# A change to a kernel

A Trainium2 kernel in raw Bass. Each change is traced through the code before it is run; then its result is given, and at the end why.

## The inputs

From the reference program:

~~~python
kernel_name = 'mk_macaron_d2_jaxref_r8_595ff7'
~~~

The reference program's inputs, by name, type and shape:

~~~text
L0_attn_x: float32 [4, 1024, 128]
L0_attn_Wq: float32 [128, 128]
L0_attn_Wk: float32 [128, 128]
L0_attn_Wv: float32 [128, 128]
L0_attn_Wo: float32 [128, 128]
L0_attn_norm_w: float32 [128]
L0_ffn_Wg: float32 [128, 8]
L0_ffn_W1: float32 [8, 128, 256]
L0_ffn_W2: float32 [8, 256, 128]
L1_attn_key_in: float32 [256, 4, 128]
L1_attn_value_in: float32 [256, 4, 128]
L1_attn_ln_g: float32 [128]
L1_attn_ln_b: float32 [128]
L1_attn_Wu: float32 [256, 128]
L1_attn_bu: float32 [256]
L1_attn_Wv: float32 [256, 128]
L1_attn_bv: float32 [256]
L1_attn_Wb: float32 [128, 128]
L1_attn_bb: float32 [128]
L1_attn_qqw: float32 [128]
L1_attn_qqb: float32 [128]
L1_attn_qkw: float32 [128]
L1_attn_qkb: float32 [128]
L1_attn_lqw: float32 [128]
L1_attn_lqb: float32 [128]
L1_attn_lkw: float32 [128]
L1_attn_lkb: float32 [128]
L1_attn_Wo: float32 [128, 256]
L1_attn_bo: float32 [128]
L1_attn_w_rel: float32 [127]
L1_ffn_Wr: float32 [8, 128]
L1_ffn_W1: float32 [8, 128, 512]
L1_ffn_b1: float32 [8, 512]
L1_ffn_W2: float32 [8, 512, 128]
L1_ffn_b2: float32 [8, 128]
~~~

## The kernel

This version passes the check below. Parts that the changes do not touch are left out, as marked.

~~~python
from contextlib import ExitStack
import concourse.bass as bass
from concourse import mybir
F32 = mybir.dt.float32
BF16 = mybir.dt.bfloat16
F16 = mybir.dt.float16
I32 = mybir.dt.int32
ALU = mybir.AluOpType
ACT = mybir.ActivationFunctionType
AX = mybir.AxisListType.X
ds = bass.ds
P = 128
# ... lines 13 to 16 left out
C_STRICT = 256
C_BACK = C_STRICT + 64
# ... lines 19 to 23 left out
def program(nc, d, out):
    B, L, D = d["x"].shape
    T = B * L
# ... lines 27 to 36 left out
    with ctx:
# ... lines 38 to 64 left out
        arena = sb("arena", [P, 11520])
# ... lines 66 to 69 left out
        strict, back = (consts[:, i:i + P // 2].bitcast(BF16) for i in (C_STRICT, C_BACK))
# ... lines 71 to 123 left out
        UNITS = T // P + E
        PAIRS = {k: HALVES[k] * UNITS // 2 for k in HALVES}
        SLOT_TILES = {k: 2 * n for k, n in PAIRS.items()}
        BODY = 8
        YRING = 4
        TOK = 16
# ... lines 130 to 146 left out
        assert UNITS % BODY == 0
        starts = sb("starts", [1, 2, UNITS])
        tcmp = {k: rt[0:1, 2:5, :].rearrange("p a b -> p (a b)")[:, 0:h * UNITS * E]
                .rearrange("p (h t e) -> p h t e", h=h, e=E) for k, h in HALVES.items()}
        tsum = {k: rt[0:1, 5, 0:2 * h * UNITS].rearrange("p (a h t) -> p a h t", a=2, h=h) for k, h in HALVES.items()}
        pair_e = sb("pair_e", [1, 2 * UNITS // BODY], I32)
# ... lines 153 to 183 left out
        def load_w2(sp):
            sp.wait_ge(*ln0.at("turned", NS))
            sp.wait_ge(*moe0.at("xrow", 16 * B))
# ... lines 187 to 367 left out
        def ln_tensor(pe, s, after, early=None):
# ... lines 369 to 392 left out
        def ln_scalar(act, s, after=None, behind=None, early=None):
            def norms(i):
                for g, (a, b) in enumerate(s["groups"]):
# ... lines 396 to 431 left out
                        behind(i)
                return [lambda i=i: rows(i) for i in range(NS)]
            norms(0)
            following = [a // TPS for a, b in s["groups"]] if s["halves"] else []
            for i in range(NS):
                if i + 1 < NS and i + 1 not in following:
                    norms(i + 1)
                evict(i)
                if i + 1 in following:
                    norms(i + 1)
            if after is not None:
                after(NS - 2)
                after(NS - 1)
        warm_sem = sem("table_warm")
        warmed = [0]
        def warm(act, function):
            warmed[0] += 1
            c = warmed[0]
            nc.scalar.activation(eps[:, c:c + 1], eps[:, 0:1], function).then_inc(warm_sem, 1)
        R_P, R_GRID, R_KEPT, R_V, R_W, R_INC, R_A, R_B, R_C, R_D, R_K1 = range(11)
        def v3(i):
            return rt[:, i, :].rearrange("p (t e) -> p t e", e=E)
        def over_e(a):
            return a.unsqueeze(2).to_broadcast([P, NT, E])
        def over_t(a):
            return a.unsqueeze(1).to_broadcast([P, NT, E])
        QUAD = 4
        FLIGHT = 4
        RINGS = dict(xT=2, act=2, low=2, down=4, y=2)
        RING = 2
        SEARCH = 15
        GROUP = NT // B
        ROUND = 12582912.0
        loaded = [sem(f"loaded{b}") for b in range(B)]
        gathered = [sem(f"gathered{k}") for k in range(BODY)]
        ystored = [sem(f"ystored{k}") for k in range(YRING)]
        brought = [sem(f"brought{k}") for k in range(TOK)]
        GATHERED, YSTORED, BROUGHT = ([[0] for i in range(n)] for n in (BODY, YRING, TOK))
        xdram, ydram = {}, {}
        def tiles_of(t):
            return 1 if t % (UNITS // 2) == UNITS // 2 - 1 else 2
        def gathered_by(s, t):
            return gathered[t % BODY], GATHERED[t % BODY][s["index"]] + \
# ... lines 475 to 481 stand in the diff
                mine = [t for t in range(PAIRS[k]) if t % BODY == i]
                GATHERED[i].append(GATHERED[i][-1] + sum(16 * tiles_of(t) for t in mine))
            for i in range(YRING):
                YSTORED[i].append(YSTORED[i][-1] + 16 * len(range(i, PAIRS[k], YRING)))
            for i in range(TOK):
                BROUGHT[i].append(BROUGHT[i][-1] + 16 * len(range(i, k * NT, ring)) * (i < ring))
        xhl = arena[:, 0:4096].bitcast(BF16).rearrange("p (t c) -> p t c", c=2 * P)
        lo_hot = [arena[:, 4096 + 1024 * i:5120 + 1024 * i].bitcast(F16).rearrange("p (c t) -> p c t", t=PART)
                  for i in range(2)]
        hi_hot = arena[:, 6144:6144 + NSLOT * PART // 2].bitcast(F16).rearrange("p (c t) -> p c t", t=PART)
        hi_tok = [arena[:, 6784 + NSLOT * PART // 2 * i:6784 + NSLOT * PART // 2 * (i + 1)].bitcast(F16)
                  .rearrange("p (c t) -> p c t", t=PART) for i in range(2)]
        ysb = arena[:, 4096:4096 + YRING * W].rearrange("p (k j n) -> p k j n", k=YRING, j=2)
        ytok = rt[:, 0:8, :].rearrange("p a (k n) -> p (a k) n", n=P)
        def moe(stage, ln, index, FC, w1, w2, wr, bias, top2, order, lg=None, ahead=4, ring=TOK, back=None, amid=None):
            K, n = (2 if top2 else 1), SLOT_TILES[2 if top2 else 1]
            s = layer_sems("moe", dict(logits=1, exp=1, ptT=2 - K, count=(2 - K) * (SEARCH + 1), thr=2 - K,
                                       prefix=3 - K, placed=3, cols=2 - K, xrow=16 * B, cast=n // 2 * bias,
                                       xhi=(2 - K) * (n // 2), onehot=2 * K,
                                       inv=2 * K, idx=K, half=(K - 1) * NT, turned=n // 2, up=n // 2, gelu=n // 2 * bias, comb=NT,
                                       **{q: RINGS[q] + n // 2 for q in RINGS}))
            s["route"] = sem(f"{stage}_route")
            s.base["route"] = 0
# ... lines 505 to 510 stand in the diff
            def take(words):
                nonlocal o
                o += words
                return turned[:, o - words:o]
            rows = take(2 * BODY * P)
            s["xs"] = rows.rearrange("p (t c) -> p t c", c=P) if K == 1 else \
                rows.bitcast(BF16).rearrange("p (t c) -> p t c", c=2 * P)
            s["hh"], s["hl16"] = (take(2 * FC * W).bitcast(BF16).rearrange("p (k n) -> p k n", k=4) for i in range(2))
            s["h32"] = take(2 * FC * W).rearrange("p (k n) -> p k n", k=2)
            s["xT_t"] = rt[:, 6:8, :].bitcast(BF16)
            return s
        def moe_tensor(pe, s, weights=(), biases=False):
            FC, K, tiles = s["FC"], s["K"], s["tiles"]
            router = bank[6]
            if s["ln"] is not None:
                ln_tensor(pe, s["ln"], ln_logits(pe, s["ln"], s["wr"], K)).then_inc(s["logits"], 1)
            pe.wait_ge(ld["consts"], 16)
            if biases:
                gau_bias(pe)
            if not s["top2"]:
                pe.wait_ge(*s.at("route", s["mark"]["p"]))
                for k in range(2):
                    last = nc.tensor.transpose(bank[7][:, P * k:P * k + P], rt[:, R_P, P * k:P * k + P], ident)
                last.then_inc(s["ptT"], 1)
                for mark in s["mark"]["counts"]:
                    pe.wait_ge(*s.at("route", mark))
                    nc.tensor.matmul(bank[7][:, 256:260], same_expert, count_in, start=True, stop=True)\
                        .then_inc(s["count"], 1)
                pe.wait_ge(*s.at("route", s["mark"]["above"]))
                nc.tensor.matmul(bank[7][:, 256:257], same_expert, count_in[:, 0:1], start=True, stop=True)\
                    .then_inc(s["count"], 1)
                pe.wait_ge(*s.at("route", s["mark"]["goal"]))
                for k in range(2):
                    last = nc.tensor.transpose(bank[7][:, 260 + E * k:260 + E * k + E], thr_in[:, k, :], ident[0:E, 0:E])
                last.then_inc(s["thr"], 1)
                pe.wait_ge(*s.at("route", s["mark"]["ties"]))
                nc.tensor.matmul(router[:, 0:256], back, eqb, start=True, stop=False)
                nc.tensor.matmul(router[:, 0:256], ones_bf[:], inc, start=False, stop=True).then_inc(s["prefix"], 1)
            pe.wait_ge(*s.at("placed", 1))
            nc.tensor.matmul(within(K), strict, all_tiles(K), start=True, stop=True)
            nc.tensor.matmul(total(K), ones_bf[:], all_tiles(K), start=True, stop=True)\
                .then_inc(s["prefix"], 1)
            for q in range(2 * K):
                pe.wait_ge(*s.at("onehot", q + 1))
                for t in range(PART):
                    last = nc.tensor.matmul(by_slot[q // 2], lo_hot[q % 2][:, :, t], hi_tok[q % 2][:, 0:UNITS, t],
# ... lines 557 to 559 left out
            pairs = s["pairs"]
# ... lines 561 to 564 left out
            def packed(c):
                return pe.value_load(pair_e[0:1, ds(c, 1)], min_val=0, max_val=E ** BODY - 1)
            PER = 2
            def expert(packs, k):
                found = []
                for unit in range(PER * k, PER * k + PER):
                    e = (packs[unit // BODY] // E ** (unit % BODY)) % E
                    found.append((pe.snap(e * (FC * P)), pe.snap(e * P) if s["bias"] else None))
                return found
            def turn(t):
                k, js = t % BODY, js_of(t)
                pe.wait_ge(*gathered_by(s, t))
                pe.wait_ge(*s.at("xT", t + 1))
                if K == 1:
                    for j in js:
                        last = nc.tensor.transpose(bank[7 * (k % 2)][:, P * j:P * j + P], s["xs"][:, 2 * (k % BODY) + j], ident)
                else:
                    o = bank[7 * (k % 2)][:].bitcast(BF16)
                    for h in range(2):
                        for j in js:
                            last = nc.tensor.transpose(o[:, W * h + P * j:W * h + P * j + P],
                                                       s["xs"][:, 2 * (k % BODY) + j, P * h:P * h + P], ident_bf[:])
# ... lines 587 to 602 left out
            def down(t, e):
                k, r, js = t % BODY, t % 2, js_of(t)
# ... lines 605 to 620 left out
            def known(t):
                if len(packs) * BODY < PER * (t + 1):
# ... lines 623 to 631 left out
            for t in range(pairs):
                if t + 3 < pairs:
                    turn(t + 3)
                if t + 2 < pairs:
# ... lines 636 to 638 left out
        def moe_scalar(act, s, meanwhile=None, late=()):
            FC = s["FC"]
# ... lines 641 to 669 left out
            if s["bias"]:
                act.wait_ge(ld["consts2"], 64)
                for c in range(2 * s["pairs"] // BODY):
                    pack = act.value_load(pair_e[0:1, ds(c, 1)], min_val=0, max_val=E ** BODY - 1)
                    for k in range(BODY // 2):
                        biased(BODY // 2 * c + k, [act.snap((pack // E ** unit) % E * FC) for unit in (2 * k, 2 * k + 1)])
            else:
                for t in range(s["pairs"]):
                    plain(t, t % 4)
        within, total = (lambda K, i=i: bank[7][:, NMAX - i * E * HALVES[K]:NMAX - (i - 1) * E * HALVES[K]] for i in (2, 1))
        by_slot = bank[7][:, 0:UNITS], bank[5][:, 0:UNITS]
# ... lines 681 to 685 left out
        def moe_credits(dve, s):
            for i, (q, ring) in enumerate(RINGS.items()):
                nc.vector.memset(credit[:, 20 + i:21 + i], 0.0).then_inc(s[q], ring)
            for q, ring in RINGS.items():
                dve.wait_ge(*s.at(q, ring))
        def moe_vector(dve, s, early=None, late=None):
# ... lines 692 to 793 left out
            for h in range(H):
                g = slice(E * h, E * (h + 1))
                done(nc.vector.tensor_scalar(before[:, g], within(K)[:, g], float(P * UNITS * h - 1), None, ALU.add))
# ... lines 797 to 805 left out
            for k, pick in enumerate(picks):
# ... lines 807 to 815 left out
            def tokens(h):
                dve.wait_ge(*s.at("inv", 2 * h + 2))
                nc.vector.tensor_scalar(token[:, UNITS * h:UNITS * (h + 1)], by_slot[h], T / 2, None, ALU.add).then_inc(s["idx"], 1)
            for q in range(2 * K):
# ... lines 820 to 825 left out
                done(nc.vector.tensor_tensor(hi_hot[:, 0:UNITS], iota[:, UNITS * h:UNITS * (h + 1)],
                                             hi.to_broadcast([P, UNITS, PART]), ALU.is_equal))
                done(nc.vector.tensor_tensor(hi_tok[q % 2][:, 0:UNITS], hi_hot[:, 0:UNITS],
                                             token_no[K][:, part].unsqueeze(1).to_broadcast([P, UNITS, PART]), ALU.mult))
# ... lines 830 to 832 left out
            pairs = s["pairs"]
            compared, summed = tcmp[K], tsum[K]
            done(nc.vector.tensor_tensor(compared, starts[:, 1:2].unsqueeze(3).to_broadcast([1, H, UNITS, E]),
                                         end[0:1].rearrange("p (h e) -> p h e", h=H).unsqueeze(2)
                                         .to_broadcast([1, H, UNITS, E]), ALU.is_ge))
            done(nc.vector.tensor_reduce(summed[:, 0], compared, AX, ALU.add))
            done(nc.vector.tensor_scalar(summed[:, 1], summed[:, 0], float(E - 1), None, ALU.min))
            done(nc.vector.tensor_tensor(summed[:, 0], summed[:, 1], starts[:, 0:1].to_broadcast([1, H, UNITS]), ALU.mult))
            packed = summed[:, 1].rearrange("p h t -> p (h t)")[:, 0:H * UNITS // BODY]
            done(nc.vector.tensor_reduce(packed, summed[:, 0].rearrange("p h (c k) -> p (h c) k", k=BODY), AX, ALU.add))
            nc.vector.tensor_copy(pair_e[:, 0:H * UNITS // BODY], packed).then_inc(s["placed"], 2)
# ... lines 844 to 858 left out
            def copy_turned(t):
                k = t % BODY
# ... lines 861 to 875 left out
            def low(t):
                k, r = t % BODY, t % 2
                dve.wait_ge(*s.at("act", t + 1 + RING))
                if s["bias"]:
                    dve.wait_ge(*s.at("cast", t + 1))
                nc.vector.tensor_tensor(s["hl16"][:, k % 4], s["h32"][:, r], s["hh"][:, k % 4], ALU.subtract)\
                    .then_inc(s["low"], 1)
            def finish(t):
                k, turns = t % BODY, t // YRING
                dve.wait_ge(*s.at("down", t + 1 + RINGS["down"]))
                dve.wait_ge(ystored[k % YRING], YSTORED[k % YRING][s["index"]] + 16 * turns)
                nc.vector.tensor_copy(ysb[:, k % YRING], bank[5 + k % 2][:, 0:W].rearrange("p (j n) -> p j n", j=2))\
                    .then_inc(s["y"], 1)
            if early is not None:
                early(dve)
            copy_turned(0)
            copy_turned(1)
            cast(0)
            low(0)
            copy_turned(2)
            for t in range(pairs):
                if t + 1 < pairs:
                    cast(t + 1)
                if t + 3 < pairs:
                    copy_turned(t + 3)
                if t + 1 < pairs:
                    low(t + 1)
                finish(t)
                for i in s["amid"].get(t + 1, ()):
                    combine_one(dve, s, i)
            if late is not None:
                late(dve)
        def result(s, n):
            k, i = n // QUAD % s["K"], n % QUAD
            quad = n // (QUAD * s["K"])
            return s["order"][QUAD * quad + i], k, QUAD * quad + i
        def combine_one(dve, s, n):
            K, ring = s["K"], s["ring"]
            t, k, nth = result(s, n)
            dve.wait_ge(brought[n % ring], BROUGHT[n % ring][s["index"]] + 16 * (n // ring + 1))
            if k:
                dve.wait_ge(*s.at("half", nth + 1))
            at = place(K, t)
            nc.vector.scalar_tensor_tensor(x[:, t, :], ytok[:, n % ring], small[:, 3 + k, at:at + 1], x[:, t, :],
                                           ALU.mult, ALU.add).then_inc(s["comb" if k == K - 1 else "half"], 1)
# ... lines 921 to 926 stand in the diff
                    t, _, nth = result(s, n)
                    dve.wait_ge(*s.at("comb", nth + 1))
                    next_stats([t])
            if K == 2 and next_stats is not None:
                for i in range(QUAD * quad, QUAD * (quad + 1)):
                    dve.wait_ge(*s.at("comb", i + 1))
                    next_stats([s["order"][i]])
        def combine_all(dve, s, next_ln=None, last=None):
            if next_ln is None:
                for n in range(sum(len(a) for a in s["amid"].values()), s["K"] * NT):
                    combine_one(dve, s, n)
                return
            groups = next_ln["groups"]
            halves = ln_halves if next_ln["halves"] else ln_rows
            blocks = lambda g: halves(dve, next_ln, range(groups[g][0] // TPS, groups[g][1] // TPS))
            counted = 0
            def count(tiles):
                nonlocal counted
                ln_stats(next_ln, tiles)
                counted += len(tiles)
            def behind():
                for g, (a, b) in enumerate(groups[:-1]):
                    while counted < b:
                        yield
                    yield from moments_by_steps(dve, next_ln, g)
                    if 1 <= g < len(groups) - (1 if next_ln["rows"] else 2):
                        yield from blocks(g - 1)
            chain = behind()
            for quad in range(NT // QUAD):
                combine(dve, s, quad, count, chain)
            finish_steps(chain)
            lows = iter(()) if next_ln["rows"] else blocks(len(groups) - 3)
            for step, _ in enumerate(moments_by_steps(dve, next_ln, len(groups) - 1)):
                if step % 6 == 5:
                    next(lows, None)
            finish_steps(lows)
            if last is not None:
                last(dve)
            if not next_ln["rows"]:
                for g in (len(groups) - 2, len(groups) - 1):
                    finish_steps(blocks(g))
        def rows_sync(sp, s):
            rows = s["xdram"].rearrange("(t p) c -> p t c", p=P)
# ... lines 970 to 977 left out
        def moe_sync(sp, s):
            for t in range(s["pairs"]):
# ... lines 980 to 982 left out
        def moe_pool(pool, s, meanwhile=None):
# ... lines 984 to 988 left out
            for t in range(s["pairs"]):
                if t % (UNITS // 2) == 0:
                    pool.wait_ge(*s.at("idx", 1 + t // (UNITS // 2)))
                if t >= s["ahead"]:
                    pool.wait_ge(*s.at("turned", t - s["ahead"] + 1))
                for j in range(tiles_of(t)):
                    tile = 2 * t + j
                    nc.gpsimd.indirect_dma_start(
                        out=s["xs"][:, 2 * (t % BODY) + j], out_offset=None, in_=s["xdram"],
                        in_offset=bass.IndirectOffsetOnAxis(ap=token[:, tile:tile + 1], axis=0))\
                        .then_inc(gathered[t % BODY], 16)
                if t in s["amid"]:
                    if t == min(s["amid"]):
                        results_stored(pool, s, UNITS // 2)
                    for n in s["amid"][t]:
                        bring_one(pool, s, n)
            if meanwhile is not None:
                meanwhile(pool)
        def results_stored(pool, s, pairs):
            for r in range(YRING):
                pool.wait_ge(*stored_by(s, r, pairs))
        def bring_one(pool, s, n):
            K, ring, back = s["K"], s["ring"], s["back"]
            t, k, nth = result(s, n)
            if n >= back:
                pool.wait_ge(*s.at("comb" if k == K - 1 else "half", result(s, n - back)[2] + 1))
            at = place(K, t)
            nc.gpsimd.indirect_dma_start(
                out=ytok[:, n % ring], out_offset=None,
                in_=s["ydram"][0:P * UNITS] if K == 2 and at < PART else s["ydram"],
                in_offset=bass.IndirectOffsetOnAxis(ap=slot_i[:, k, at:at + 1], axis=0))\
                .then_inc(brought[n % ring], 16)
        def moe_bring_all(pool, s):
            left = list(range(sum(len(a) for a in s["amid"].values()), s["K"] * NT))
            half = left if not s["amid"] else [n for n in left if n < s["K"] * NT // 2]
            if s["amid"]:
                for n in half:
                    bring_one(pool, s, n)
                left = left[len(half):]
            results_stored(pool, s, s["pairs"])
            for n in left:
                bring_one(pool, s, n)
# ... lines 1031 to 1041 left out
        for i, n in enumerate(("kt", "v", "am", "oT", "sq", "S", "pre")):
# ... lines 1043 to 1100 left out
                    last = nc.tensor.matmul(O[:, 0:P], ga["S"][:, i % 2], ga["qT"][:, tok], start=False, stop=True)
# ... lines 1102 to 1205 left out
        def gla_credits(dve):
            for i, (q, v) in enumerate((("qcopied", 2), ("fused", 1), ("scaled", 4), ("act1", 2), ("am", 2),
# ... lines 1208 to 1326 left out
            for _ in range(4 * TPS):
                next(chain)
            finish_steps(by_turns(rms_by_steps(ready, NT), chain))
            finish_steps(by_turns(moments_by_steps(dve, next_ln, last - 1), updates(last)))
            finish_steps(moments_by_steps(dve, next_ln, last))
        NJ = L // P
        au = sems("gau", "stat", "chain", "scal", "norm", "moved", "turned", "copied", "high", "low", "b", "bs", "uvp", "uv",
                  "qkp", "qkc", "dve", "first", "z", "zt", "ztc", "o", "add", "rb", "sel", "rows")
        l6 = sems("logits6", "stat", "scal", "norm", "turned", "copied", "lg", "lgc", "hl", "xrow0", "xrow1")
        uv = arena[:, 0:4096].rearrange("p (k n f) -> p k n f", k=2, n=B)
        qk = arena[:, 4096:6144].rearrange("p (k n f) -> p k n f", k=2, n=B)
        bs = arena[:, 6144:7168].rearrange("p (k f) -> p k f", k=2)
        z = arena[:, 7168:9216].rearrange("p (k n f) -> p k n f", k=2, n=B)
        zT = arena[:, 9216:10240].rearrange("p (n c f) -> p n c f", n=B, c=2)
        junk = arena[:, 10240:11520].rearrange("p (a f) -> p a f", a=10)
        kern = sb("kern", [P, 4, 10])
        OFF = [0, 1, 3, 6]
        by_step = lambda ap: ap.rearrange("p (n j f) -> p j n f", n=B, f=P)
        x_step = x[:].rearrange("p (n j) f -> p j n f", n=B)
        step_tiles = lambda j: [NJ * n + j for n in range(B)]
        def gau_pool(pool):
            pool.wait_ge(ld["gau"], LD_GAU)
            for n in range(B):
                for i in range(2):
                    nc.gpsimd.tensor_scalar(rotqk[:, n, P * i:P * i + P], rot[:, n, :], cols[:, 3 + i:4 + i], 0.0,
                                            ALU.mult, ALU.add).then_inc(pr["gau"], 1)
                nc.gpsimd.tensor_copy(bias10[:, OFF[n]:OFF[n] + n + 1], wrel[:, 3 - n:4]).then_inc(pr["gau"], 1)
            nc.gpsimd.tensor_copy(wuvh[:], wuv).then_inc(pr["gau"], 1)
            pool.wait_ge(pr["gau"], 13)
            nc.gpsimd.tensor_tensor(wuvl[:], wuv, wuvh[:], ALU.subtract).then_inc(pr["gau"], 1)
        def gau_select(pool):
            nc.gpsimd.memset(rot_sel, 0.0).then_inc(au["sel"], 1)
            pool.wait_ge(au["sel"], 1)
            for i in range(2):
                nc.gpsimd.tensor_copy(rot_sel[:, i].rearrange("p (q f) -> p q f", q=3)[:, :, 0],
                                      cols[:, 5 + i:6 + i].to_broadcast([P, 3])).then_inc(au["sel"], 1)
        def gau_rows(pool):
            n = 0
            def done(ins):
                nonlocal n
                n += 1
                ins.then_inc(au["rows"], 1)
                pool.wait_ge(au["rows"], n)
# ... lines 1370 to 1375 stand in the diff
            done(nc.gpsimd.tensor_copy(rot_hi, rot_f))
            done(nc.gpsimd.tensor_copy(rot_rows[32:64], rot_hi[32:64]))
            done(nc.gpsimd.tensor_tensor(rot_f, rot_f, rot_hi, ALU.subtract))
            done(nc.gpsimd.tensor_copy(rot_rows[64:BR], rot_f[64:BR]))
        GAU_ROWS = 7
        def gau_bias(pe):
            pe.wait_ge(au["sel"], 3)
            for n in range(B):
                for i in range(2):
                    last = nc.tensor.matmul(bank[2 + n // 2][0:BR, 256 * (n % 2) + P * i:256 * (n % 2) + P * i + P],
                                            rot_sel[:, i, :], rot[:, n, :], start=True, stop=True)
            last.then_inc(au["rb"], 1)
        def gau_scalar_bias(act):
            act.wait_ge(au["rb"], 1)
            for i in range(2):
                nc.scalar.activation(rot_f[:, NMAX * i:NMAX * (i + 1)], bank[2 + i][0:BR, :], ACT.Copy).then_inc(au["rb"], 1)
        def rows6_pool(pool, j):
            x6 = xn[:].rearrange("p (n j) f -> p j n f", n=B)[:, j]
            pool.wait_ge(l6["norm"], B * (j + 1))
            if j >= 2:
                pool.wait_ge(l6[f"xrow{j % 2}"], 16 * (j // 2))
            nc.gpsimd.tensor_copy(x6hl[:, j % 2, :, 0:P], x6).then_inc(l6["hl"], 1)
            pool.wait_ge(l6["hl"], 2 * j + 1)
            nc.gpsimd.tensor_tensor(x6hl[:, j % 2, :, P:2 * P], x6, x6hl[:, j % 2, :, 0:P], ALU.subtract)\
                .then_inc(l6["hl"], 1)
        def gau_rows_pool(pool, s):
# ... lines 1402 to 1408 stand in the diff
                rows6_pool(pool, j)
        def rows6_sync(sp, s):
            for j in range(NJ):
                sp.wait_ge(l6["hl"], 2 * j + 2)
                sp.dma_start(s["xdram"].rearrange("(n j p) c -> j p n c", n=B, p=P)[j], x6hl[:, j % 2])\
                    .then_inc(l6[f"xrow{j % 2}"], 16)
        LOOSE = NJ - 2
        turned_bank = lambda j: bank[1] if j > LOOSE else bank[0]
        logits_bank = lambda j: bank[2 + j - LOOSE] if j >= LOOSE else bank[0]
        def gau_tensor(pe, router):
            pe.wait_ge(au["rows"], GAU_ROWS)
            def base(j):
                pe.wait_ge(au["copied"], j + 1)
                pe.wait_ge(au["high"], j + 1)
                nc.tensor.matmul(bank[0][:], wbT[:], by_step(xnT)[:, j], start=True, stop=True).then_inc(au["b"], 1)
            def values(j):
                pe.wait_ge(au["low"], j + 1)
                for n in range(B):
                    at = B * j + n
                    ps = bank[1 + n % 2][:]
                    tok = slice(P * j + L * n, P * j + L * n + P)
                    if at >= 2:
                        pe.wait_ge(au["uv"], at - 1)
                    nc.tensor.matmul(ps, ones_bf[0:BR, 0:P], uvrows[:], start=True, stop=False)
                    nc.tensor.matmul(ps, xh[:, tok], wuvh[:], start=False, stop=False)
                    nc.tensor.matmul(ps, xl[:, tok], wuvh[:], start=False, stop=False)
                    nc.tensor.matmul(ps, xh[:, tok], wuvl[:], start=False, stop=True).then_inc(au["uvp"], 1)
            def turn(j):
                pe.wait_ge(au["norm"], B * (j + 1))
                if j >= 5:
                    pe.wait_ge(l6["lgc"], j - 4)
                elif j >= 1:
                    pe.wait_ge(au["bs"], j)
                for n in range(B):
                    last = nc.tensor.transpose(bank[0][:, P * n:P * n + P], x2n[:, j % 2, n], ident)
                last.then_inc(au["turned"], 1)
            def heads(j):
                pe.wait_ge(au["bs"], j + 1)
                for n in range(B):
                    if n % 2 == 0 and j >= 1:
                        pe.wait_ge(au["qkc"], 2 * (j - 1) + n // 2 + 1)
                    ps = bank[3 + n // 2][:, 256 * (n % 2):256 * (n % 2) + 256]
                    nc.tensor.matmul(ps, ones_bf[0:BR, 0:P], rot_rows[:, 2 * P * n:2 * P * (n + 1)], start=True, stop=False)
# ... lines 1452 to 1464 left out
            def turn6(j):
# ... lines 1466 to 1472 left out
                for n, t in enumerate(step_tiles(j)):
# ... lines 1474 to 1493 left out
            for j in range(NJ + 4):
                new, mixed, moved = j < NJ, 0 <= j - 2 < NJ, 0 <= j - 4
                if new:
                    turn(j)
                if mixed:
                    turn_z(j - 2)
                if new:
                    base(j)
                elif moved:
                    turn6(j - 4)
                if mixed:
                    outputs(j - 2)
                if new:
                    values(j)
                    heads(j)
                if new and moved:
                    turn6(j - 4)
                if moved:
                    logits(j - 4)
        def gau_scalar(act):
            warm(act, ACT.Silu)
            def base(j):
                act.wait_ge(au["b"], j + 1)
                nc.scalar.activation(bs[:, j % 2], bank[0][:], ACT.Silu, bias=cols[:, 2:3]).then_inc(au["bs"], 1)
            def norms(j):
                act.wait_ge(au["scal"], j + 1)
                if j >= 2:
                    act.wait_ge(au["turned"], j - 1)
                for n, t in enumerate(step_tiles(j)):
                    nc.scalar.activation(x2n[:, j % 2, n], x[:, t, :], ACT.Identity, bias=nwt[:, S_NB + 1, t:t + 1],
                                         scale=nwt[:, S_RS + 1, t:t + 1]).then_inc(au["norm"], 1)
            def move(j):
                act.wait_ge(au["norm"], B * (j + 1))
                for n, t in enumerate(step_tiles(j)):
                    nc.scalar.activation(x[:, t, :], x[:, t, :], ACT.Identity, bias=nwt[:, S_NB, t:t + 1],
                                         scale=nwt[:, 0, t:t + 1]).then_inc(au["moved"], 1)
            def values(j, batches):
                if j >= 2:
                    act.wait_ge(au["z"], j - 1)
                for n in batches:
                    act.wait_ge(au["uvp"], B * j + n + 1)
                    nc.scalar.activation(uv[:, j % 2, n], bank[1 + n % 2][:], ACT.Silu).then_inc(au["uv"], 1)
            def turned(j):
                act.wait_ge(au["turned"], j + 1)
                ps = bank[0][:].rearrange("p (n f) -> p n f", n=B)
                for t, q in ((xnT, "copied"), (xh, "high")):
                    nc.scalar.activation(by_step(t)[:, j], ps, ACT.Identity, bias=cols[:, 1:2], scale=cols[:, 0:1])\
                        .then_inc(au[q], 1)
            def heads(j):
                for h in range(2):
                    act.wait_ge(au["qkp"], 2 * j + h + 1)
                    nc.scalar.activation(qk[:, j % 2, 2 * h:2 * h + 2], bank[3 + h][:].rearrange("p (a f) -> p a f", a=2),
                                         ACT.Copy).then_inc(au["qkc"], 1)
            def first_terms(j):
                if j >= 2:
                    act.wait_ge(au["zt"], 2 * (j - 1))
                act.wait_ge(au["uv"], B * (j + 1))
                act.wait_ge(au["dve"], kernel_known[j])
                for n in (1, 2, 3, 0):
                    nc.scalar.activation(z[:, j % 2, n], uv[:, j % 2, 0, 0:EH], ACT.Copy,
                                         scale=kern[:, 3, OFF[n]:OFF[n] + 1]).then_inc(au["first"], 1)
            def norms6(j):
                act.wait_ge(l6["scal"], j + 1)
                for t in step_tiles(j):
                    nc.scalar.activation(xn[:, t, :], x[:, t, :], ACT.Identity, bias=nwt[:, S_NB, t:t + 1],
                                         scale=nwt[:, S_RS, t:t + 1]).then_inc(l6["norm"], 1)
            def turned_z(j):
                if j >= 1:
                    act.wait_ge(au["o"], j)
                for h in range(2):
                    act.wait_ge(au["zt"], 2 * j + h + 1)
                    nc.scalar.activation(zT[:, 2 * h:2 * h + 2], bank[5 + h][:].rearrange("p (a c f) -> p a c f", a=2, c=2),
                                         ACT.Copy).then_inc(au["ztc"], 1)
            def turned6(j):
                act.wait_ge(l6["turned"], j + 1)
                nc.scalar.activation(x6T[:, j % 2], turned_bank(j)[:], ACT.Identity).then_inc(l6["copied"], 1)
            def logits(j):
                act.wait_ge(l6["lg"], j + 1)
                nc.scalar.activation(lg_row.rearrange("p (h n j e) -> p h n j e", h=2, n=B, e=E)[:, j // HSTEPS, :, j % HSTEPS],
                                     logits_bank(j)[:, 0:B * E].rearrange("p (n e) -> p n e", n=B), ACT.Copy).then_inc(l6["lgc"], 1)
            for j in range(NJ + 4):
                new, mixed, moved = j < NJ, 0 <= j - 2 < NJ, 0 <= j - 4
                if new:
                    if j == 0:
                        norms(0)
                    turned(j)
                if mixed:
                    turned_z(j - 2)
                if new:
                    base(j)
                if 0 <= j - 1 < NJ:
                    first_terms(j - 1)
                if new:
                    move(j)
                    values(j, (0, 1))
                    if j + 1 < NJ:
                        norms(j + 1)
                    values(j, (2, 3))
# ... lines 1592 to 1735 left out
                    half()
                if mixing:
                    dve.wait_ge(au["first"], B * j + 3)
                    mixed(term(1, 3))
                if moving:
                    step(S_RS)
                if mixing:
                    mixed_so_far()
                    term(2, 2)
                if moving:
                    moments_so_far()
                    moved(nc.vector.tensor_tensor(one(S_NB), one(S_NEG), one(S_RS), ALU.mult))
                    if five is not None:
                        moved(nc.vector.tensor_tensor(one(S_NB + 1), one(S_NEG), one(S_RS + 1), ALU.mult))
                        moved(nc.vector.tensor_scalar(one(0), one(S_RS), 1.0, None, ALU.add))
                if mixing:
                    mixed(term(2, 3))
                if moving:
                    moments_so_far()
                    if five is not None:
                        nc.vector.memset(credit[:, 16:17], 0.0).then_inc(au["scal"], 1)
                    if six is not None:
                        nc.vector.memset(credit[:, 17:18], 0.0).then_inc(l6["scal"], 1)
                if mixing:
                    mixed_so_far()
                    mixed(term(3, 3))
                    mixed_so_far()
                    dve.wait_ge(au["first"], B * (j + 1))
                    nc.vector.tensor_tensor(z[:, par], z[:, par], uv[:, par, :, EH:2 * EH], ALU.mult).then_inc(au["z"], 1)
                    dve.wait_ge(au["z"], j + 1)
            for j in range(-3, NJ + 1):
                five = j + 3 if j + 3 < NJ else None
                six = j - 1 if 0 <= j - 1 < NJ else None
                if six is not None:
                    add(six)
                if five is not None:
                    combine(dve, s, five, stats5)
                scales_and_heads(five, six, j + 1)
        W0 = dict(FC=FC0, w1=(w1h0, w1l0), w2=(w2h0, w2l0), wr=wrc[:, 0, :], bias=False, top2=False)
        W1 = dict(FC=FC1, w1=(w1h1, w1l1), w2=(w2h1, w2l1), wr=wrc[:, 1, :], bias=True, top2=True)
        in_order = list(range(NT))
        by_steps = [t for j in range(NJ) for t in step_tiles(j)]
        ln0 = layernorm(x, xn, [GROUP, GROUP, NT - 2 * GROUP], raw=lambda i: (loaded[TPS * i // GROUP], 16))
# ... lines 1779 to 1790 stand in the diff
        @block.sync
        def _(sp):
            load_sync(sp)
            rows_sync(sp, moe0)
            load_w2(sp)
            moe_sync(sp, moe0)
            rows_sync(sp, moe2)
            moe_sync(sp, moe2)
            rows_sync(sp, moe3)
            moe_sync(sp, moe3)
            rows6_sync(sp, moe6)
            moe_sync(sp, moe6)
            HALF_B = GROUP // 2
            for g in range(2 * B):
                sp.wait_ge(*moe6.at("comb", HALF_B * (g + 1)))
                h, b = g // B, g % B
                first = GROUP * b + HALF_B * h
                sp.dma_start(out[b].rearrange("(a p) n -> p a n", p=P)[:, HALF_B * h:HALF_B * (h + 1)],
                             x[:, first:first + HALF_B]).then_inc(stored, 16)
            sp.wait_ge(stored, 16 * 2 * B)
        @block.gpsimd
        def _(pool):
            nc.gpsimd.memset(ones_bf[:], 1.0).then_inc(pr["pool"], 1)
            nc.gpsimd.memset(ones_f[:], 1.0).then_inc(pr["pool"], 1)
            nc.gpsimd.memset(eps[:], 0.5).then_inc(pr["pool"], 1)
            pool.wait_ge(ld["ident"], 16)
            nc.gpsimd.tensor_copy(ident_bf[:], ident).then_inc(pr["pool"], 1)
            pool.wait_ge(pr["w0l"], 2)
            moe_pool(pool, moe0, gau_pool)
            moe_bring_all(pool, moe0)
            gla_pool(pool, rows_pool(pool))
            moe_pool(pool, moe2)
            moe_bring_all(pool, moe2)
            gau_select(pool)
            ln_rows_pool(pool, ln3)
            moe_pool(pool, moe3, gau_rows)
            gau_rows_pool(pool, moe3)
            moe_pool(pool, moe6)
            moe_bring_all(pool, moe6)
        @block.vector
        def _(dve):
            gla_credits(dve)
            moe_credits(dve, moe0)
            norm0_vector(dve, ln0)
            moe_vector(dve, moe0, lambda dve: split_low(dve, 0), lambda dve: split_low(dve, 1))
            moe_credits(dve, moe2)
            dve.wait_ge(pr["gau"], 14)
            gla_prepare(dve)
            combine_all(dve, moe0, ln1, gla_first_products)
            gla_vector(dve, ln2)
            dve.wait_ge(pr["rows"], ROWS_DONE)
            moe_vector(dve, moe2)
            moe_credits(dve, moe3)
            combine_all(dve, moe2, ln3)
            moe_vector(dve, moe3)
            moe_credits(dve, moe6)
            gau_vector(dve, moe3)
            moe_vector(dve, moe6)
            combine_all(dve, moe6)
        @block.scalar
        def _(act):
            act.wait_ge(pr["pool"], 3)
            warm(act, ACT.Identity)
            moe_scalar(act, moe0, split_high, late=ln_scalar(act, ln0, behind=first_high(act)))
# ... lines 1855 to 1857 left out
            moe_scalar(act, moe2, late=ln_scalar(act, ln2))
            ln_scalar(act, ln3)
            gau_scalar_bias(act)
            moe_scalar(act, moe3)
            act.wait_ge(ld["gau"], LD_GAU)
            gau_scalar(act)
            moe_scalar(act, moe6)
        @block.tensor
        def _(pe):
# ... lines 1867 to 1870 left out
            moe_tensor(pe, moe0, [(pr["w0l"], 2)])
            ln_tensor(pe, ln1, gla_queries(pe, ln1), gla_first_keys(pe))
            gla_tensor(pe, ln1)
            moe_tensor(pe, moe2)
# ... lines 1875 to 1877 left out
            moe_tensor(pe, moe3, [(au["rb"], 3)], biases=True)
            gau_tensor(pe, wrc[:, 1, :])
            moe_tensor(pe, moe6)
def kernel(**inputs):
# ... lines 1882 to 1909 left out
    T = a['L0_attn_x'].shape[0] * a['L0_attn_x'].shape[1]
# ... lines 1911 to 1948 left out
~~~

## The check

Each version is built for the chip and then run in the instruction-level simulator with its race detector on. The run must end, and the outputs must be finite and agree with the reference within bounds. A version can fail by a data race, a semaphore race, a deadlock, NaN or inf, wrong values, a read of memory that it has not written, or a refusal by the build. The simulator fills memory that was never written with NaN and refuses most reads of bytes that still belong to an earlier tile.

## Change 1, to the kernel above

~~~diff
--- before.py
+++ after.py
@@ -475,7 +475,7 @@
                 sum(16 * tiles_of(u) for u in range(t % BODY, t + 1, BODY))
         def stored_by(s, r, pairs):
             return ystored[r], YSTORED[r][s["index"]] + 16 * len(range(r, pairs, YRING))
-        for name, k, ring in (("moe0", 1, TOK), ("moe2", 1, TOK), ("moe3", 2, TOK), ("moe6", 2, 2 * QUAD)):
+        for name, k, ring in (("moe0", 1, TOK), ("moe2", 1, TOK), ("moe3", 2, 2 * QUAD), ("moe6", 2, 2 * QUAD)):
             xdram[name] = nc.dram_tensor(f"xrows_{name}", [T, k * P], F32 if k == 1 else BF16, kind="Internal").ap()
             ydram[name] = nc.dram_tensor(f"y_{name}", [SLOT_TILES[k] * P, P], F32, kind="Internal").ap()
             for i in range(BODY):
@@ -505,6 +505,7 @@
             s["lg"] = bank[6][:, 0:256] if lg is None else lg
             s.update(ln=ln, FC=FC, w1=w1, w2=w2, wr=wr, bias=bias, top2=top2, index=index, order=order, K=K, tiles=n)
             s.update(ahead=ahead, ring=ring, back=ring if back is None else back, amid=amid or {})
+            s["done_amid"] = {n for ns in s["amid"].values() for n in ns}
             s["xdram"], s["ydram"] = xdram[stage], ydram[stage]
             s["pairs"] = n // 2
             o = 0
@@ -921,6 +922,8 @@
         def combine(dve, s, quad, next_stats, chain=iter(())):
             K = s["K"]
             for n in range(QUAD * K * quad, QUAD * K * (quad + 1)):
+                if n in s["done_amid"]:
+                    continue
                 combine_one(dve, s, n)
                 if K == 1:
                     some_steps(chain)
@@ -1370,6 +1373,8 @@
             pool.wait_ge(au["rb"], 3)
             for k in range(BODY):
                 pool.wait_ge(gathered[k], GATHERED[k][moe3["index"] + 1])
+            for r in range(2 * QUAD):
+                pool.wait_ge(brought[r], BROUGHT[r][moe3["index"]] + 16 * len(moe3["done_amid"]) // (2 * QUAD))
             done(nc.gpsimd.tensor_copy(rot_hi, rot_f))
             done(nc.gpsimd.tensor_copy(rot_rows[0:32], rot_hi[0:32]))
             done(nc.gpsimd.tensor_tensor(rot_f, rot_f, rot_hi, ALU.subtract))
@@ -1402,7 +1407,8 @@
             results_stored(pool, s, s["pairs"])
             for j in range(NJ):
                 for n in range(2 * QUAD * j, 2 * QUAD * (j + 1)):
-                    bring_one(pool, s, n)
+                    if n not in s["done_amid"]:
+                        bring_one(pool, s, n)
                 if j >= 7:
                     rows6_pool(pool, j - 7)
             for j in range(NJ - 7, NJ):
@@ -1779,12 +1785,14 @@
         by_half = sorted(in_order, key=lambda t: place(2, t))
         AMID = UNITS // 2 + 6
         amid = {t: [2 * (t - AMID), 2 * (t - AMID) + 1] for t in range(AMID, UNITS)}
+        at_pair = [AMID + n * (UNITS - AMID) // (6 * QUAD) for n in range(6 * QUAD)]
+        first_steps = {t: [n for n, a in enumerate(at_pair) if a == t] for t in sorted(set(at_pair))}
         moe0 = moe("moe0", ln0, 0, **W0, order=in_order, back=FLIGHT)
         ln1 = layernorm(x, xn, [8, 8, 8, 4, 4], halves=True)
         ln2 = layernorm(x, xn, [24, 8], raw=lambda i: (gl["add"], TPS * (i + 1)))
         moe2 = moe("moe2", ln2, 1, **W0, order=in_order, back=FLIGHT)
         ln3 = layernorm(x, xn, [8, 8, 8, 8], raw=lambda i: moe2.at("comb", TPS * (i + 1)), halves="rows")
-        moe3 = moe("moe3", ln3, 2, **W1, order=by_steps, back=2 * QUAD)
+        moe3 = moe("moe3", ln3, 2, **W1, order=by_steps, ahead=BODY, ring=2 * QUAD, amid=first_steps)
         moe6 = moe("moe6", None, 3, **W1, order=by_half, lg=lg_row, ahead=BODY, ring=2 * QUAD, amid=amid)
         moe6["ready"] = [(l6["lgc"], NJ)]
         stored = sem("stored")
~~~

### Trace

1. The hunks, in order.
   - Ring table: the moe3 `ring` goes from TOK=16 to `2 * QUAD`=8. It touches BROUGHT counts.
   - `s["done_amid"]`: a new Python set.
   - `combine`: skips results already in that set (DVE).
   - `gau_rows`: eight added waits on `brought[r]` (Pool).
   - `gau_rows_pool`: skips brings already made.
   - moe3 call: `ahead` 4→BODY=8, `ring=8`, `back` now defaults to ring=8, `amid=first_steps`. `at_pair` and `first_steps` are new. It touches `xs` slots, `rt`, `x`, `ydram`, and the semaphores `half`, `comb`, `turned` and `ystored`.

2. Sizes. The `ln3` groups [8,8,8,8] give NT=32. `rt[:, R_P, P*k...]` for k<2 gives 256-word rows, and the logits take 256 columns, so E=8 fits. Then UNITS=40, and moe3 has 40 pairs, since `t % (UNITS // 2)` splits them into two halves of 20. AMID=26. `at_pair[n] = 26 + n*14//24`: n=0→26, n=8→30, n=15→34, n=22→38, n=23→39. Keys run 26..39. DVE looks up `s["amid"].get(t + 1, ())` with t+1 in 1..40, so every key is met.

3. BROUGHT counts. With k*NT=64 and ring 8, each i<8 gains 16*8=128, and i≥8 gains 0. Brings n=0..63 on `brought[n % 8]` give eight each, which agrees. moe6 therefore starts from the right base. `combine_one` waits base+16*(n//8+1): n=23 in slot 7 waits base+48. The `gau_rows` wait is base+16*24//8 = base+48, three brings per slot, also equal.

4. Can two brings fill one semaphore out of order, or overwrite an unread slot? `if n >= back:` waits for result n-8. As 8 = QUAD*K, n-8 has the same k, and the count is its nth+1. For n=8 (k=0) that is `half` ≥ 1 from n=0; for n=23 (k=1) it is n=15, nth 7, `comb` ≥ 8. Those increments sit on the DVE instruction that read the slot, and that instruction had waited for the earlier bring's full 16. So one bring per slot is in flight. The Trainium skill's DMA page warns that two DMAs in flight on one semaphore can satisfy a wait early; the chain excludes that.

5. Do brings read `ydram` before it is written? At t=26 Pool runs `results_stored(pool, s, UNITS // 2)`: each `ystored[r]` reaches base+16*5=80, covering pairs 0..19, tiles 0..39. Results 0..23 are quads 0..2, hence `by_steps` tiles 8b+j with j=0,1,2. The source is `ydram[0:P * UNITS]` when `at < PART`. The body of `place` is left out, but the `lg_row` view "(h n j e)" with `j // HSTEPS` puts the first steps in half 0. With 32 tiles, four batches and two halves, HSTEPS is 4, so j=0..2 give `at` below 16. Slots of half h start at P*UNITS*h in `before`, so both picks lie in the stored half. The narrowed source does not touch rows still being stored for pairs 20..39.

6. Does `ytok` meet live `rt` data in the middle of the experts? Ring 8 uses eight 128-word slots, which is rows 0..3. `xT_t` is rows 6:8, disjoint; at the old ring of 16, slots 12..15 would have fallen on it, and the new ring avoids this. `tcmp` and `tsum` (rows 2:5 and 5) are consumed by DVE before `placed`, which precedes the pairs. A bring comes after stores that descend from DVE `finish`, so routing reads by DVE are ordered before it.

7. `ahead=8`: gather t waits `turned` ≥ t-7. Slot t%8 was last used by pair t-8, whose PE read is turn number t-7. t=8 waits 1, t=39 waits 32; exact. `gathered[t % BODY]` therefore has only one pair outstanding. For t<8 the writes into slots 4..7 now start at once. Are older readers there? `idx` ≥ 1 precedes them, and it follows PE's `inv` matmuls, themselves after PE's moe2 turns and ln3 logits. The order is carried.

8. The end of the gathers matters to `gau_rows`. Formerly Pool knew turned ≥ 36 there, and now the explicit gather wait gives 32. Where `rot_hi` lies is left out; could it be in slots that pairs 32..35 still occupy? Bring 23 at t=39 waits `comb` for n=15, done by DVE at key 34, thus issued after `finish(33)` and `copy_turned(36)` in that DVE loop. `down` for pair 33 comes in the PE loop after `turn(36)`. So Pool still knows pairs through 36 are turned, no weaker than before. The left-out allocation cannot be checked further; the added `brought` waits cover landing of the new DMAs, though not DVE reading of `ytok`.

9. `rot_f` is written by ACT before moe3 routing and read after the gathers, so it has to survive routing. Its placement is not printed. If it or `rot_hi` lay in `rt` rows 0..3, the new slots would meet it. Routing's own use of those rows (`tcmp` on partition 0) speaks against `rot_f` there; for `rot_hi` no printed line decides.

10. `x` written early. `combine_one` now updates tiles of steps 0..2 during moe3. ln3 reads `x` for normalisation; those reads precede experts, stores and brings, so the write is ordered after them. ACT's gau reads of `x` wait for `au["scal"]`, which DVE raises after stats. In `combine` the skip leaves the K==2 part: for quad 0, `comb` ≥ 1..4 and `next_stats` still run, and those increments exist.

11. Deadlock? At t=26 Pool has issued gathers 0..26 and waits for stores of pairs ≤19. `finish(19)` needs PE turns up to 22, all gathered. At t=30 bring 8 waits for n=0, combined after `finish(25)`, which needs pair 28: issued. At t=39, n=23 waits for `finish(33)`, needing pair 36: issued. DVE at key 26 waits for Pool at t=26, which needs turned ≥ 19 and pairs ≤19 stored. No cycle. In `gau_rows_pool` n=24 waits for n=16, already combined amid; quads 3..7 are then brought as DVE combines them. The `gau_rows` waits are on Pool's own issued DMAs.

12. Weighing. Semaphore totals, ring reuse, half-0 source and ordering all agree. The riskiest new access is the mid-loop bring into `rt` rows 0..3 together with `gau_rows` scratch at unseen addresses; slot reuse is closed by `if n >= back:` with its `comb`/`half` wait, and the early `ydram` read by `results_stored(pool, s, UNITS // 2)`. The forecast is a pass, with a data race over unseen scratch as the residual risk.

Verdict before the run: it passes the check (chance of passing: 80 in 100).

### Result

The version failed with a data race.

~~~text
RaceCondition: Single-core race (core 0)
WRITE(arena) without proper synchronization with prior op READ(arena) that updates ystored0 to 320, but this WRITE only waited on ystored0 >= 304. The prior op is SDMA packets on HWDGE queue of SP (qSPDynamicHW) engines 0,1,2,3,4,5,6,7,8,9,10,11,12,13,14,15 (#130 on engine 0).
Prior Instruction I-273 :  SP DMACopy wait:S[moe_y]>=83 out=[dt.float32@y_moe3_set+1179648:[[128, 128], [16384, 2], [1, 128]]] in=[dt.float32@arena_set+4096:[[11520, 128], [128, 2], [1, 128]]] queue=qSPDynamicHW mode=Copy oob_is_err=True cce_op=AluOpType.bypass single_packet=False ant_dge_precooked=True  update:S[ystored0]+=16
Current Instruction I-10593 : ACT Activation wait:S[gau_qkp]>=1 out=[dt.float32@arena_set+4096:[[11520, 128], [1, 512]]] in=[dt.float32@bank3_set:[[512, 128], [1, 512]], 0, 1, 0] func=ActivationFunctionType.Copy  update:S[gau_qkc]++1
~~~

## Trying a fix

The read is SP's moe3 store of pair 36 from `ysb` slot 0: `moe_y` 83 is 22 + 22 + 2 + 37, and `ystored0` reaches 160 + 16 * 10 = 320. The write is ACT's `heads(0)` into `qk`, also at arena 4096. Its 304 is inherited from DVE's `finish(36)`, 160 + 16 * 9. Formerly every bring followed `results_stored(pool, s, s["pairs"])`, so DVE's first `combine` carried all stores to ACT. With `amid=first_steps`, steps 0 to 2 need only pairs 0 to 19 stored, and that path is gone. `qk` half 0 covers all four `ysb` slots, so the repair must wait for the final store of each. The first writer is the right place; early brings remain. `qk` half 1, `uv`, `bs`, `z` and `zT` lie outside `ysb`.

~~~diff
--- before.py
+++ after.py
@@ -1547,4 +1547,7 @@
                         .then_inc(au[q], 1)
             def heads(j):
+                if j == 0:
+                    for r in range(YRING):
+                        act.wait_ge(*stored_by(moe3, r, moe3["pairs"]))
                 for h in range(2):
                     act.wait_ge(au["qkp"], 2 * j + h + 1)
~~~

Each of the four waits asks for 320, the exact total after moe3, so both ACT writes of `heads(0)` follow the last reads of `ysb`. SP's stores depend on DVE's `finish` and on no work of `gau_scalar`, so no cycle arises. Stores of moe6 follow this GAU work and cannot race the waits. The remaining risk is another access, at an address not printed, that also relied on the old late brings; the run had not reached every later step. Chance of passing: 80 in 100.

The patched version passed the check.

The run confirms that the four final-store waits close the reported race and that no further fault shows in the simulator; the patched version was not run on a chip. The patch cures the fault and keeps the early brings. ACT's `heads(0)` gives up its overlap with the last moe3 stores. A Pool wait in `gau_rows`, before `au["rows"]` is complete, would be another place; it was not run.

## Why change 1 failed

The rule, from the Trainium skill's DMA page, is that only a DMA's full completion count shows that it has finished. Before the change the order was indirect: Pool's full `results_stored` came before the bring of result 0, DVE's `combine` waited for that bring, and `au["scal"]` led through ACT's norms and the PE turn to `heads(0)`. A chip has no other order either, so a late store could put `qk` values in `ydram`; how often was not run.

The trace in hindsight. No step compared `ysb` with the gau buffers in `arena`; step 1 lists `xs`, `rt`, `x` and `ydram` and omits `arena`. Step 10 came nearest: "In `combine` the skip leaves the K==2 part". It checked that the `comb` increments exist, but did not ask what the dropped `brought` wait had carried. Step 5 had already noted that the early brings wait only for pairs 0 to 19.

Printed lines sufficed to raise the question, although the body of `moe_sync` and part of `gau_vector` are left out: `ysb = arena[:, 4096:4096 + YRING * W]`, `qk = arena[:, 4096:6144]`, the position of `results_stored` in `gau_rows_pool`, and ACT's `heads`, whose only wait was for `qkp`. `gau_rows` comes before that `results_stored`, so `au["rows"]` carries no such order.

Step 9's remark that routing "speaks against" a place for `rot_f` is conjecture. Step 12's "ordering all agree" is false, because the order between the last stores and `heads(0)` was lost. Its residual race over unseen scratch was a different place, and the patched version passed with that scratch untouched. The counts in steps 2 to 4, 7 and 11 hold on recount.

To carry over. When a change starts a consumer earlier or skips a wait, list every order that wait carried indirectly, and check buffers of the next stage that share memory with DMA sources whose last stores the old wait had covered.
